# A change to a kernel

A Trainium2 kernel in raw Bass. Each change is traced through the code before it is run; then its result is given, and at the end why.

## The inputs

From the reference program:

~~~python
kernel_name = 'mk_decoder_preln_d1_seqx_r8_5b6403'
~~~

The reference program's inputs, by name, type and shape:

~~~text
x: float32 [32, 128, 128]
ctx_1024: float32 [32, 77, 128]
L0_attn_Wq: float32 [128, 128]
L0_attn_bq: float32 [128]
L0_attn_Wk: float32 [128, 128]
L0_attn_bk: float32 [128]
L0_attn_Wv: float32 [128, 128]
L0_attn_bv: float32 [128]
L0_attn_Wp: float32 [128, 128]
L0_attn_bp: float32 [128]
L0_xattn_Wq: float32 [128, 128]
L0_xattn_bq: float32 [128]
L0_xattn_Wk: float32 [128, 128]
L0_xattn_bk: float32 [128]
L0_xattn_Wv: float32 [128, 128]
L0_xattn_bv: float32 [128]
L0_xattn_Wo: float32 [128, 128]
L0_xattn_bo: float32 [128]
L0_ffn_Wg: float32 [128, 8]
L0_ffn_bg: float32 [8]
L0_ffn_W1: float32 [8, 128, 512]
L0_ffn_b1: float32 [8, 512]
L0_ffn_W2: float32 [8, 512, 128]
L0_ffn_b2: float32 [8, 128]
L0_ffn_gamma: float32 [128]
L0_ffn_beta: float32 [128]
~~~

## The kernel

This version passes the check below. Parts that the changes do not touch are left out, as marked.

~~~python
import concourse.bass as bass
from concourse import mybir
from contextlib import ExitStack
F32 = mybir.dt.float32
F16 = mybir.dt.float16
BF16 = mybir.dt.bfloat16
I32 = mybir.dt.int32
U32 = mybir.dt.uint32
ALU = mybir.AluOpType
ACT = mybir.ActivationFunctionType
AX = mybir.AxisListType
P = 128
SEQS, L, D, LC = 32, 128, 128, 77
H, HD = 16, 8
GS = 4
NG = SEQS // GS
TOK = GS * L
CTOK = GS * LC
NJ, NB = 4, 4
VW = 32
VG = 16
SCALE = 1.0 / 8.0 ** 0.5
EPS = 1e-5
E, HID = 8, 512
NTOK = SEQS * L
TOPK = 2
HC = HID // P
REGION = NTOK + P
ROUND = 8
NT = -(-((NTOK * TOPK) // P + E - 1) // ROUND) * ROUND
# ... lines 31 to 51 stand in the diff
        self.seq = slot - LAG if cross else slot
        self.group, self.i = self.seq // GS, self.seq % GS
        self.keys = LC if cross else L
def steps_of():
    out = []
    for slot in range(SLOTS):
# ... lines 58 to 62 left out
STEPS = steps_of()
NS = len(STEPS)
SELF_STEP = {st.seq: st.at for st in STEPS if not st.cross}
CROSS_STEP = {st.seq: st.at for st in STEPS if st.cross}
def parts_of(st):
    if not st.cross and st.slot < LAG:
        return (0, 1)
    if st.cross and st.slot >= SEQS:
        return (0, 1)
# ... lines 72 to 81 stand in the diff
            if part == 0 and st.cross:
                at = 0
            if at == j and 0 <= g < NG:
                out.append((name, g))
    return out
def places(st, slot, part):
    return st.slot // GS if st.slot % GS == slot and part in parts_of(st) else None
ALL_ITEMS = FIRST_ITEMS + [it for st in STEPS for j in range(NJ) for it in items_at(st, j)]
TAIL_ITEMS = [(name, g) for g in range(NG) for name in ("x3t", "log", "pos") if (name, g) not in ALL_ITEMS]
# ... lines 91 to 94 left out
def decoder_layer(nc, x, ctx_t, w_self, b_self, bp, w_cross, b_cross, bo, wg, bg, w1, b1, w2, b2,
# ... lines 96 to 98 left out
    with stack:
        def sb(name, shape, dt=F32):
            return stack.enter_context(nc.sbuf_tensor(name, shape, dt))
        def pb(name, shape, dt=F32):
            return stack.enter_context(nc.psum_tensor(name, shape, dt))
        def sem(name):
            return stack.enter_context(nc.semaphore(name))
        x_rows = x.rearrange("(g i) l d -> l g i d", i=GS)
        out_rows = out.rearrange("s l d -> l s d")
        routed = nc.dram_tensor("routed", (SPARE + P, PAYW), F32, kind="Internal").ap()
        expert_out = nc.dram_tensor("expert_out", (YROWS + P, D), F32, kind="Internal").ap()
        def parts_in_dram(name, width):
# ... lines 111 to 118 stand in the diff
        bcross = sb("bcross", [P, 3])
        bqk = sb("bqk", [P, 5])
        bqk2 = sb("bqk2", [P, 3])
        cosb = sb("cosb", [P, L])
        sinb = sb("sinb", [P, L])
        onesr = sb("onesr", [P, NB, P], BF16)
        idf = sb("idf", [P, P])
# ... lines 126 to 136 stand in the diff
        ebaser, iota8 = etab[:, 0, :], etab[:, 1, :]
# ... lines 138 to 145 stand in the diff
        rs1 = sb("rs1", [P, GS])
        ve1 = sb("ve1", [P, GS])
        xn1 = sb("xn1", [P, GS, D])
        xc = sb("xc", [P, 2, GS, D])
        xnt = sb("xnt", [P, TOK])
# ... lines 151 to 159 left out
        X1S = 2
        x1 = sb("x1", [P, X1S, D])
        x1c = sb("x1c", [P, RING, D])
        st2 = sb("st2", [P, 2, 6])
# ... lines 164 to 181 stand in the diff
        lg = sb("lg", [P, GS, E])
        top = sb("top", [P, GS, 8])
# ... lines 184 to 194 left out
        slot = sb("slot", [P, GS, E])
# ... lines 196 to 232 left out
        S = [pb(f"S{i}", [P, 512]) for i in range(2)]
        ST = [pb(f"ST{i}", [P, 512]) for i in range(2)]
        AV = pb("AV", [P, 512])
# ... lines 236 to 246 stand in the diff
        s_cb = sem("s_cb")
# ... lines 248 to 255 stand in the diff
        s_ot = sem("s_ot")
        s_w = [sem(f"s_w{i}") for i in range(2)]
        s_wf = [sem(f"s_wf{i}") for i in range(2)]
        s_bvb = sem("s_bvb")
        s_cbp = sem("s_cbp")
        s_raw1 = sem("s_raw1")
# ... lines 262 to 273 left out
        s_xn1 = sem("s_xn1")
        s_parts = sem("s_parts")
        s_x1 = sem("s_x1")
# ... lines 277 to 287 left out
        s_x1c = sem("s_x1c")
        s_none = sem("s_none")
        s_hot = sem("s_hot")
        s_scat = sem("s_scat")
# ... lines 292 to 304 stand in the diff
            eng.compute_val(value)
            eng.wait_ge(s_ready, 1)
# ... lines 307 to 343 left out
        s_fin = sem("s_fin")
# ... lines 345 to 358 stand in the diff
        ) + tuple((bqk2[32 * b:32 * b + 32, :], by_row(b_cross, 3, b)) for b in range(NB)) + tuple(
            (onesr[32 * j:32 * j + 32, :, :], ones_rows[32 * j:32 * j + 32, j, :, :]) for j in range(NJ))
        SET_STEPS = 7
# ... lines 362 to 370 stand in the diff
            sp.dma_start(edges[:, :], tile_edge).then_inc(s_edges, 16)
            def weights(e):
                at = slice(e * HID, (e + 1) * HID)
                sp.dma_start(w1s[:, at], w1[e, :, :]).then_inc(s_wts, 16)
# ... lines 375 to 382 stand in the diff
                sp.dma_start(ctxb[:, :], ctx_t[:, g * CTOK:(g + 1) * CTOK]).then_inc(s_ctx, 16)
            def park(name, dram, parts, g):
                sp.wait_ge(s_rep[name], 16 * 4 * g)
                sp.dma_start(dram.rearrange("h p n -> p h n"), parts).then_inc(s_park[name], 16)
            def spread(name, dram, rows, g, first):
                sp.wait_ge(s_park[name], 16 * (g + 1))
                for c in range(4):
                    h = c // 2 if first else c % 2
                    sp.dma_start(rows[c::4, :, :], dram[h].rearrange("(b i) n -> i b n", b=NB)).then_inc(s_rep[name], 16)
            def rows_q(g):
                sp.wait_ge(s_parts, 2 * g + 1)
                park("q", q_parts, rpart[:, 0, :, :], g)
                spread("q", q_parts, qs[:, g % 2, :, :], g, True)
            def rows_k(g):
                sp.wait_ge(s_parts, 2 * g + 2)
                park("k", k_parts, rpart[:, 1, :, :], g)
                spread("k", k_parts, ks[:, g % 2, :, :], g, False)
            def rows_q2(g):
                sp.wait_ge(s_q2lo, g + 1)
                park("q2", q2_parts, q2part[:, :, :], g)
                spread("q2", q2_parts, q2s[:, g % 2, :, :], g, True)
            def rows_k2(g):
                sp.wait_ge(s_k2lo, g + 1)
                park("k2", k2_parts, k2part[:, :, :], g)
                spread("k2", k2_parts, k2s[:, g % 2, :, :], g, False)
            def keep(g):
                sp.wait_ge(s_xn2, CROSS_STEP[g * GS + GS - 1] + 1)
# ... lines 410 to 432 stand in the diff
            for e in range(E):
                c = sp.value_load(countsi[0:1, e:e + 1], min_val=0, max_val=NTOK)
                sp.dma_start(routed[bass.ds(c + e * REGION, P), :], filler[:, :]).then_inc(s_fill, 16)
            sp.wait_ge(s_fill, 16 * (E + 1))
            sp.wait_ge(s_scat, scat_count(NG - 1))
            sp.wait_ge(s_tab, 1)
# ... lines 439 to 462 left out
        def _(pe):
# ... lines 464 to 484 left out
            def scores(st, p):
                scores_ready(st, p)
                for b in range(NB):
# ... lines 488 to 494 stand in the diff
                if beside:
                    scores_ready(beside, j)
                rows = slice(32 * j, 32 * j + 32)
# ... lines 498 to 511 stand in the diff
                    for pair in range(2):
                        for j in (2 * m, 2 * m + 1):
                            b, c = 2 * pair + second, 2 * (j % 2) + pair
                            at = VW * (st.i * H + NB * j + b) + VG * (1 - second)
# ... lines 516 to 538 stand in the diff
                if c > 1:
                    pe.wait_ge(s_wf[bank], c - 1)
                if name == "xnt":
                    pe.wait_ge(s_xn1, g * GS + GS)
                    for i in range(GS):
                        last = tr(w[:, i * L:(i + 1) * L], xn1[:, i, :], idf[:, :])
                elif name in ("q", "rq", "k", "rk"):
                    fb, fc = item("xnt", g)
                    pe.wait_ge(s_wf[fb], fc)
                    if g == 0:
                        pe.wait_ge(s_perm, 4)
# ... lines 550 to 556 stand in the diff
                        pe.wait_ge(s_perm, 6)
# ... lines 558 to 569 stand in the diff
                    last = mm(w[:, :], wqk2[:, 0, :], x2t[:, :], start=True, stop=True)
                elif name == "x3t":
                    pe.wait_ge(s_xn2, CROSS_STEP[g * GS + GS - 1] + 1)
                    for i in range(GS):
                        last = tr(w[:, i * L:(i + 1) * L], pay[:, g % 2, i, 0, 0:D], idf[:, :])
                elif name == "log":
                    fb, fc = item("x3t", g)
                    pe.wait_ge(s_wf[fb], fc)
                    for i in range(GS):
                        last = mm(w[:, i * E:(i + 1) * E], xn3t[:, i * L:(i + 1) * L], wgs[:, :], start=True, stop=True)
                else:
# ... lines 581 to 584 left out
                    for i in range(1, GS):
                        mm(w[:, i * E:GS * E], onesb[:, :], hb[:, 0:GS - i, :].rearrange("p i e -> p (i e)"),
                           start=False, stop=False)
# ... lines 588 to 622 stand in the diff
            mm(S[0][:, 0:E], onesb[:, :], seenb[:, :], start=True, stop=False)
            for i in range(GS):
                last = mm(S[0][:, 0:E], onesb[:, :], hotb[:, i, :], start=False, stop=(i == GS - 1))
            last.then_inc(s_cnt, 1)
# ... lines 627 to 666 left out
            for n in range(CHUNKS):
                for k in range(TOPK):
                    pe.wait_ge(s_y2[k][n % 4], 16 * (n // 4 + 1))
                    last = mm(SUM[n % 4][:, :], idf[:, :], y2[n % 4][:, k, :], start=False, stop=(k == TOPK - 1))
                last.then_inc(s_add, 1)
# ... lines 672 to 674 left out
        def _(act):
            act.wait_ge(s_ready, 1)
            act.activation(gexp[:, :], half[:, :], ACT.Copy)
            def move(dst, src, s, **kw):
# ... lines 679 to 696 stand in the diff
                    act.wait_ge(s_park["q" if k == 0 else "k"], 16 * g)
                act.activation(rpart[:, k, 0, :], ra[:, k, :], ACT.Copy).then_inc(s_rhi, 1)
            def work(name, g):
                bank, c = item(name, g)
# ... lines 701 to 703 left out
                act.wait_ge(s_w[bank], c)
# ... lines 705 to 718 left out
                elif name == "q2":
                    if g:
                        act.wait_ge(s_park["q2"], 16 * g)
                    act.activation(q2part[:, 0, :], w[:, :], ACT.Identity, bias=bqk2[:, 0:1]).then_inc(s_q2hi, 1)
                elif name == "x3t":
                    move(xn3t[:, :], w[:, :], s_wf[bank])
                    act.activation(pay[:, g % 2, :, 1, 0:D], pay[:, g % 2, :, 0, 0:D], ACT.Copy).then_inc(s_copy, 1)
# ... lines 726 to 752 stand in the diff
                work(name, g)
                if name in ("rq", "rk"):
                    high_part(0, ("rq", "rk").index(name))
# ... lines 756 to 767 stand in the diff
                    gate(g)
            act.activation(onormt[:, 0:GS], half[:, :], ACT.Gelu)
            act.wait_ge(s_tab, 1)
            def turn(m, c, has):
                if has(1):
# ... lines 773 to 777 left out
                    for q in range(HC):
                        last = act.activation(ht[:, k, q, :], S[k][:, q * P:(q + 1) * P], ACT.Gelu,
# ... lines 780 to 789 left out
        def _(dve):
            V = nc.vector
            dve.wait_ge(s_ready, 1)
            def bias_rows():
                dve.wait_ge(s_const, 16 * len(CONSTS))
# ... lines 795 to 829 stand in the diff
                else:
                    dve.wait_ge(s_xfree, st.group + 1)
# ... lines 832 to 841 stand in the diff
                dve.wait_ge(s_raw2, n + 1)
                V.bn_aggr(mv2[:, n % 2, :], st2[:, n % 2, :]).then_inc(s_x1, 1)
            def work(name, g):
                bank, c = item(name, g)
# ... lines 846 to 888 left out
            def mark(g):
                n = 2 * GS
                dve.wait_ge(s_route, g * CHOOSE + n)
                routed_step(g, n + 1, V.tensor_copy(topf[:, :, :], topi[:, :, 0:TOPK]))
                routed_step(g, n + 2, V.tensor_tensor(
                    hot[:, :, :, :], iota8.unsqueeze(1).unsqueeze(1).to_broadcast([P, GS, TOPK, E]),
                    topf[:, :, :].unsqueeze(3).to_broadcast([P, GS, TOPK, E]), ALU.is_equal))
                V.tensor_tensor(hotb[:, :, :], hot[:, :, 0, :], hot[:, :, 1, :], ALU.add).then_inc(s_hot, 1)
                V.tensor_tensor(gap[:, :], top[:, :, 1], top[:, :, 0], ALU.subtract).then_inc(s_gap, 1)
# ... lines 898 to 902 left out
            def place_last():
# ... lines 904 to 909 left out
                bank, c = item("pos", NG - 1)
                dve.wait_ge(s_wf[bank], c)
# ... lines 912 to 914 left out
                dve.wait_ge(s_scat, scat_count(NG - 2))
                V.tensor_copy(dest[:, :, :], destf[:, :, :])
                dve.wait_ge(s_gexp, NG)
# ... lines 918 to 939 stand in the diff
            normed_group(0)
# ... lines 941 to 952 stand in the diff
            for name, g in TAIL_ITEMS:
                if name == "pos":
                    mark(g)
# ... lines 956 to 1044 left out
        def _(pool):
# ... lines 1046 to 1057 left out
            def set_up_later():
# ... lines 1059 to 1061 left out
                G.memset(seen[:, :], 0.0).then_inc(s_none, 1)
                G.memset(pay[:, :, :, :, :], 0.0).then_inc(s_none, 1)
                pool.wait_ge(s_none, 4)
                G.tensor_copy(seenb[:, :], seen[:, :]).then_inc(s_seen, 1)
            def norm_group(g):
                pool.wait_ge(s_st1, g * GS + GS)
                G.tensor_scalar(ve1[:, :], mv1[:, :, 1], EPS, None, ALU.add).then_inc(s_nrm1, 1)
                pool.wait_ge(s_nrm1, g * 2 + 1)
# ... lines 1070 to 1076 stand in the diff
                    bank, c = item(name, g)
                    pool.wait_ge(s_wf[bank], c)
                G.tensor_tensor(ra[:, k, :], ra[:, k, :], rb[:, k, :], ALU.add).then_inc(s_sum, 1)
            def low_part(g, k):
                pool.wait_ge(s_rhi, 2 * g + k + 1)
                G.tensor_tensor(rpart[:, k, 1, :], ra[:, k, :], rpart[:, k, 0, :], ALU.subtract).then_inc(s_parts, 1)
            def norm_instance(st):
                n = st.at
                mean, var = mv2[:, n % 2, 0:1], mv2[:, n % 2, 1:2]
                pool.wait_ge(s_x1, n + 1)
                G.tensor_scalar(ve2[:, :], var, EPS, None, ALU.add).then_inc(s_nrm2, 1)
                pool.wait_ge(s_nrm2, 2 * n + 1)
# ... lines 1089 to 1098 stand in the diff
                        if g == 0:
                            pool.wait_ge(s_none, 4)
                        if g >= 2:
                            pool.wait_ge(s_scat, scat_count(g - 2))
                            pool.wait_ge(s_keep[g % 2], 16 * (g // 2))
                    G.tensor_scalar(pay[:, st.group % 2, st.i, 0, 0:D], x2all[:, st.seq * D:(st.seq + 1) * D], mean, rs2[:, :],
                                    ALU.subtract, ALU.mult).then_inc(s_xn2, 1)
            PLACE = 10
            def place_tokens(g):
# ... lines 1108 to 1133 left out
                G.tensor_copy(dest[:, :, :], destf[:, :, :]).then_inc(s_pay, 1)
                assert n == PLACE
            def scatter(g, some):
                pool.wait_ge(s_pay, g + 1)
                for i in some:
                    for k in range(TOPK):
# ... lines 1140 to 1175 stand in the diff
            pool.wait_ge(s_x1, NS)
            for k in range(2):
                pool.wait_ge(s_keep[k], 16 * NG // 2)
            pool.wait_ge(s_fill, 16 * (E + 1))
            for n in range(CHUNKS):
                r = x2all[:, n * FC * D:(n + 1) * FC * D].rearrange("p (s d) -> p s d", d=D)
                G.tensor_tensor(r, r, betar[:, :].unsqueeze(1).to_broadcast([P, FC, D]), ALU.add).then_inc(s_xb, 1)
# ... lines 1183 to 1209 left out
          "row_id", "tile_edge", "fill")
# ... lines 1211 to 1245 left out
    rows = np.zeros((P, NJ, NB, P), bf16)
# ... lines 1247 to 1271 left out
~~~

## The check

Each version is built for the chip and then run in the instruction-level simulator with its race detector on. The run must end, and the outputs must be finite and agree with the reference within bounds. A version can fail by a data race, a semaphore race, a deadlock, NaN or inf, wrong values, a read of memory that it has not written, or a refusal by the build. The simulator fills memory that was never written with NaN and refuses most reads of bytes that still belong to an earlier tile.

## Change 1, to the kernel above

~~~diff
--- before.py
+++ after.py
@@ -31,21 +31,19 @@
 PAYW = D + 2
 SPARE = E * REGION
 YROWS = TOPK * NTOK
-LAG = 6
-CTXS = 2
+LAG = 10
+AHEAD = 2
+RING = 12
 PERIOD = {
-    (0, 0): [(1, "k2", -1)],
-    (0, 1): [(1, "v2", -1), (3, "x2t", -1)],
-    (1, 0): [(0, "q2", -1), (2, "xnt", 1)],
-    (1, 1): [(0, "q", 1), (2, "rq", 1)],
-    (2, 0): [(0, "k", 1), (2, "rk", 1)],
-    (2, 1): [(1, "v", 1), (3, "x3t", -2)],
-    (3, 0): [(2, "log", -2)],
-    (3, 1): [(1, "pos", -2)],
+    (0, 0): [(0, "q", 1), (1, "rq", 1), (2, "k", 1), (3, "rk", 1)],
+    (0, 1): [(1, "pos", -4), (2, "v", 1)],
+    (1, 1): [(0, "x2t", -1)],
+    (2, 0): [(0, "q2", -1), (2, "k2", -1)],
+    (2, 1): [(1, "v2", -1)],
+    (3, 1): [(0, "x3t", -3), (2, "xnt", 2), (3, "log", -3)],
 }
 SLOTS = SEQS + LAG
-LAST = {SEQS: [(0, "x2t"), (1, "k2"), (2, "q2"), (3, "v2")], SEQS + 1: []}
-FIRST_ITEMS = [(name, 0) for name in ("xnt", "q", "rq", "k", "rk", "v")]
+FIRST_ITEMS = [(name, 0) for name in ("xnt", "q", "rq", "k", "rk", "v")] + [("xnt", 1)]
 class Step:
     def __init__(self, at, slot, cross):
         self.at, self.slot, self.cross = at, slot, cross
@@ -72,10 +70,8 @@
     return (1,) if st.cross else (0,)
 def items_at(st, j):
     out = []
-    if st.slot in LAST:
-        return [(name, NG - 1) for at, name in LAST[st.slot] if at == j]
     for part in parts_of(st):
-        for at, name, ahead in PERIOD[(st.slot % GS, part)]:
+        for at, name, ahead in PERIOD.get((st.slot % GS, part), []):
             g = st.slot // GS + ahead
             if part == 1 and not st.cross:
                 at = NJ - 1
@@ -111,8 +107,8 @@
             return nc.dram_tensor(name, (2, P, width), F16, kind="Internal").ap()
         q_parts, k_parts = parts_in_dram("q_parts", TOK), parts_in_dram("k_parts", TOK)
         q2_parts, k2_parts = parts_in_dram("q2_parts", TOK), parts_in_dram("k2_parts", CTOK)
-        wself = sb("wself", [P, 6, D])
-        wcross = sb("wcross", [P, 4, D])
+        wself = sb("wself", [P, 2, D])
+        wcross = sb("wcross", [P, 2, D])
         wqk = sb("wqk", [P, 4, D])
         wqk2 = sb("wqk2", [P, 2, D])
         bself = sb("bself", [P, 5])
@@ -126,11 +122,8 @@
         idb = sb("idb", [P, P], BF16)
         upperb = sb("upperb", [P, P], BF16)
         onesb = sb("onesb", [P, P], BF16)
-        bprow = sb("bprow", [P, D])
-        borow = sb("borow", [P, D])
         cself = sb("cself", [P, D])
         ccross = sb("ccross", [P, D])
-        bvb = sb("bvb", [P, 2, P])
         wgs = sb("wgs", [P, E])
         bgrow = sb("bgrow", [P, E])
         etab = sb("etab", [P, 2, E])
@@ -138,8 +131,7 @@
         rowid = sb("rowid", [P, SEQS, TOPK], I32)
         half = sb("half", [P, GS])
         free_mark = sb("free_mark", [P, 1])
-        RING = 2 * GS
-        xin = sb("xin", [P, GS, D])
+        xin = sb("xin", [P, 2, GS, D])
         ctxb = sb("ctxb", [P, CTOK])
         st1 = sb("st1", [P, GS, 6])
         mv1 = sb("mv1", [P, GS, 2])
@@ -164,18 +156,20 @@
         mv2 = sb("mv2", [P, 2, 2])
         ve2 = sb("ve2", [P, 1])
         rs2 = sb("rs2", [P, 1])
-        xn2 = sb("xn2", [P, RING, D])
+        xn2 = sb("xn2", [P, 2 * GS, D])
         x2t = sb("x2t", [P, TOK])
         q2part = sb("q2part", [P, 2, TOK], F16)
         q2s = sb("q2s", [P, 2, NB, TOK], F16)
-        nmp = sb("nmp", [P, NJ, 32], BF16)
-        nmt = sb("nmt", [P, P], BF16)
+        nmp = sb("nmp", [P, 2, NJ, 32], BF16)
+        nmt = sb("nmt", [P, 2, P], BF16)
         prob = sb("prob", [P, NJ, NB * L])
         ots = sb("ots", [P, 2 * L])
         rden = sb("rden", [P, H])
         onorm = sb("onorm", [P, H, HD])
         onormt = sb("onormt", [P, L])
         x2all = sb("x2all", [P, SEQS * D])
+        raw = x2all[:, 0:10 * D].rearrange("p (k d) -> p k d", d=D)
+        wraw, wraw2, bprow, borow, bvb = raw[:, 0:4, :], raw[:, 4:6, :], raw[:, 6, :], raw[:, 7, :], raw[:, 8:10, :]
         xn3all = sb("xn3all", [P, SEQS * D])
         xn3t = sb("xn3t", [P, TOK])
         pay = sb("pay", [P, 2, GS, TOPK, PAYW])
@@ -236,11 +230,12 @@
         SM = pb("SM", [P, 512])
         W = [pb(f"W{i}", [P, 512]) for i in range(2)]
         SUM = (S[0], S[1], ST[0], ST[1])
-        SMb = SM[:, 0:64].bitcast(BF16)
+        SUMS = AV[:, 0:2 * L]
+        PROJ, MAXT, TURNED, ROWS = SM[:, 0:D], SM[:, 0:64].bitcast(BF16), SM[:, 0:2 * L], SM[:, 0:L]
         s_ready = sem("s_ready")
         s_first = sem("s_first")
         s_const = sem("s_const")
-        s_x = sem("s_x")
+        s_x = [sem(f"s_xin{i}") for i in range(2)]
         s_ctx = sem("s_ctx")
         s_set = sem("s_set")
         s_perm = sem("s_perm")
@@ -248,8 +243,14 @@
         s_xfree = sem("s_xfree")
         s_S = sem("s_S")
         s_max = sem("s_max")
-        s_sm = sem("s_sm")
-        s_smf = sem("s_smf")
+        s_maxt = sem("s_maxt")
+        s_nmt = sem("s_nmt")
+        s_turned = sem("s_turned")
+        s_onorm = sem("s_onorm")
+        s_rows = sem("s_rows")
+        s_onormt = sem("s_onormt")
+        s_proj = sem("s_proj")
+        s_res = sem("s_res")
         s_st = sem("s_st")
         s_exp = sem("s_exp")
         s_av = sem("s_av")
@@ -292,13 +293,11 @@
         s_out = sem("s_out")
         s_park = {name: sem(f"s_park_{name}") for name in ("q", "k", "q2", "k2")}
         s_rep = {name: sem(f"s_rep_{name}") for name in ("q", "k", "q2", "k2")}
+        WARM = 16
         def row_tile(p):
             return (p + 1) % NJ
-        def sm_count(what, s):
-            if what == "maxima":
-                return 1 if s == 0 else 4 * s - 2
-            c = {"sums": 3, "normed": 4, "projected": 5}[what] + 4 * s
-            return c - 1 if s == NS - 1 else c
+        def near(st, n):
+            return STEPS[st.at + n] if 0 <= st.at + n < NS else None
         def scat_count(g):
             return 16 * (GS * TOPK * (g + 1) + 1)
         def wait_alone(eng, s, value):
@@ -345,14 +344,14 @@
         def by_row(vector, width, b):
             return vector.rearrange("(j b d) n -> b j d n", j=NJ, b=NB)[b]
         FIRST = (
-            (idf[:, :], ident), (wself[:, :, :], w_self), (bself[:, :], b_self), (cosb[:, :], cos_t),
+            (idf[:, :], ident), (wraw, w_self[:, 0:4, :]), (wself[:, :, :], w_self[:, 4:6, :]), (bself[:, :], b_self), (cosb[:, :], cos_t),
             (sinb[:, :], sin_t),
         ) + tuple((bqk[32 * b:32 * b + 32, :], by_row(b_self, 5, b)) for b in range(NB))
         CONSTS = (
-            (idb[:, :], ident_bf), (wcross[:, :, :], w_cross),
+            (idb[:, :], ident_bf), (wraw2, w_cross[:, 0:2, :]), (wcross[:, :, :], w_cross[:, 2:4, :]),
             (bcross[:, :], b_cross), (upperb[:, :], upper), (etab[:, :, :], ebase), (wgs[:, :], wg),
-            (rowid[:, :, :], row_id), (bprow[:, :], bp.partition_broadcast(P)),
-            (borow[:, :], bo.partition_broadcast(P)), (bgrow[:, :], bg.partition_broadcast(P)),
+            (rowid[:, :, :], row_id), (bprow, bp.partition_broadcast(P)),
+            (borow, bo.partition_broadcast(P)), (bgrow[:, :], bg.partition_broadcast(P)),
             (b1s[:, :], b1),
             (b2row[:, :], b2.rearrange("e d -> (e d)").partition_broadcast(P)),
             (gammar[:, :], gamma.partition_broadcast(P)), (betar[:, :], beta.partition_broadcast(P)),
@@ -362,9 +361,10 @@
         block = stack.enter_context(nc.Block())
         @block.sync
         def _(sp):
-            sp.dma_start(xin[:, :, :], x_rows[:, 0, :, :]).then_inc(s_x, 16)
+            sp.dma_start(xin[:, 0, :, :], x_rows[:, 0, :, :]).then_inc(s_x[0], 16)
             for dst, src in FIRST:
                 sp.dma_start(dst, src).then_inc(s_first, 16)
+            sp.dma_start(xin[:, 1, :, :], x_rows[:, 1, :, :]).then_inc(s_x[1], 16)
             for dst, src in CONSTS:
                 sp.dma_start(dst, src).then_inc(s_const, 16)
             sp.dma_start(ctxb[:, :], ctx_t[:, 0:CTOK]).then_inc(s_ctx, 16)
@@ -375,8 +375,8 @@
                 sp.dma_start(w2s[:, at].rearrange("p (c d) -> p c d", d=D),
                              w2[e, :, :].rearrange("(c p) d -> p c d", p=P)).then_inc(s_wts, 16)
             def load_x(g):
-                sp.wait_ge(s_xfree, g)
-                sp.dma_start(xin[:, :, :], x_rows[:, g, :, :]).then_inc(s_x, 16)
+                sp.wait_ge(s_xfree, g - 1)
+                sp.dma_start(xin[:, g % 2, :, :], x_rows[:, g, :, :]).then_inc(s_x[g % 2], 16)
             def load_ctx(g):
                 bank, c = item("v2", g - 1)
                 sp.wait_ge(s_w[bank], c)
@@ -410,23 +410,23 @@
                 at = slice(g * GS * D, (g + 1) * GS * D)
                 sp.dma_start(xn3all[:, at].rearrange("p (i d) -> p i d", d=D), pay[:, g % 2, :, 0, 0:D]).then_inc(s_keep[g % 2], 16)
             rows_q(0)
-            load_x(1)
             rows_k(0)
+            load_x(2)
             for e in range(E):
                 weights(e)
             for p in range(SLOTS // GS + 1):
+                if p + 1 < NG:
+                    rows_q(p + 1)
+                    rows_k(p + 1)
+                if p + 3 < NG:
+                    load_x(p + 3)
                 if 0 <= p - 1 < NG:
+                    rows_q2(p - 1)
                     rows_k2(p - 1)
                     if p < NG:
                         load_ctx(p)
-                    rows_q2(p - 1)
-                if p + 1 < NG:
-                    rows_q(p + 1)
-                    if p + 2 < NG:
-                        load_x(p + 2)
-                    rows_k(p + 1)
-                if 0 <= p - 2 < NG:
-                    keep(p - 2)
+                if 0 <= p - 3 < NG:
+                    keep(p - 3)
             sp.wait_ge(s_scat, 16)
             sp.dma_start(routed[SPARE:SPARE + P, :], filler[:, :]).then_inc(s_fill, 16)
             sp.wait_ge(s_cnti, 1)
@@ -488,7 +488,7 @@
                     score(st, p, b)
             def shifted(st, j, beside=None):
                 if j == 0:
-                    pe.wait_ge(s_smf, sm_count("maxima", st.at))
+                    pe.wait_ge(s_nmt, st.at + 1)
                 c = NJ * st.at + j + 1
                 if c > 2:
                     pe.wait_ge(s_exp, c - 2)
@@ -498,14 +498,16 @@
                 for b in range(NB):
                     o = ST[j % 2][0:st.keys, b * L:(b + 1) * L]
                     q, k = heads_of(st, j, b)
-                    mm(o, onesr[rows, b, 0:st.keys], nmt[rows, :], start=True, stop=False)
+                    mm(o, onesr[rows, b, 0:st.keys], nmt[rows, st.at % 2, :], start=True, stop=False)
                     if beside:
                         score(beside, j, b)
                     last = mm(o, k, q, start=False, stop=True)
                 last.then_inc(s_st, 1)
             def values(st, m):
-                if m == 0 and st.at:
-                    pe.wait_ge(s_ot, st.at)
+                if m == 0:
+                    if st.at:
+                        pe.wait_ge(s_ot, st.at)
+                    dense(3, 2 * L)
                 pe.wait_ge(s_exp, NJ * st.at + 2 * m + 2)
                 v = va2 if st.cross else va
                 for second in range(2):
@@ -516,23 +518,27 @@
                             last = mm(AV[32 * c:32 * c + 32, m * L:(m + 1) * L], v[0:st.keys, st.group % 2, at:at + VW],
                                       prob[0:st.keys, j, b * L:(b + 1) * L], start=(second == 0), stop=(second == 1))
                 last.then_inc(s_av, 1)
-            def small(what, st):
-                c = sm_count(what, st.at)
-                if c > 1:
-                    pe.wait_ge(s_smf, c - 1)
-                if what == "maxima":
-                    pe.wait_ge(s_max, NJ * st.at + NJ)
-                    tr(SMb, nmp[:, :, :].rearrange("p j c -> p (j c)"), idb[:, :]).then_inc(s_sm, 1)
-                elif what == "sums":
-                    pe.wait_ge(s_ot, st.at + 1)
-                    for m in range(2):
-                        last = tr(SM[:, m * L:(m + 1) * L], ots[:, m * L:(m + 1) * L], idf[:, :])
-                    last.then_inc(s_sm, 1)
-                elif what == "normed":
-                    tr(SM[:, 0:L], onorm[:, :, :].rearrange("p h c -> p (h c)"), idf[:, :]).then_inc(s_sm, 1)
+            def maxima_turned(st):
+                pe.wait_ge(s_max, NJ * st.at + NJ)
+                if st.at >= 3:
+                    pe.wait_ge(s_res, st.at - 2)
+                tr(MAXT, nmp[:, st.at % 2, :, :].rearrange("p j c -> p (j c)"), idb[:, :]).then_inc(s_maxt, 1)
+            def sums_turned(st):
+                pe.wait_ge(s_ot, st.at + 1)
+                if st.at + 2 < NS:
+                    pe.wait_ge(s_nmt, st.at + 3)
                 else:
-                    w = wcross[:, 3, :] if st.cross else wself[:, 5, :]
-                    mm(SM[:, 0:D], onormt[:, :], w, start=True, stop=True).then_inc(s_sm, 1)
+                    pe.wait_ge(s_res, st.at)
+                for m in range(2):
+                    last = tr(TURNED[:, m * L:(m + 1) * L], ots[:, m * L:(m + 1) * L], idf[:, :])
+                last.then_inc(s_turned, 1)
+            def rows_turned(st):
+                pe.wait_ge(s_onorm, st.at + 1)
+                tr(ROWS, onorm[:, :, :].rearrange("p h c -> p (h c)"), idf[:, :]).then_inc(s_rows, 1)
+            def projected(st):
+                pe.wait_ge(s_onormt, st.at + 1)
+                w = wcross[:, 1, :] if st.cross else wself[:, 1, :]
+                mm(PROJ, onormt[:, :], w, start=True, stop=True).then_inc(s_proj, 1)
             def work(name, g):
                 bank, c = item(name, g)
                 w = W[bank]
@@ -550,7 +556,7 @@
                     last = mm(w[:, :], wqk[:, ("q", "rq", "k", "rk").index(name), :], xnt[:, :], start=True, stop=True)
                 elif name == "v":
                     for i in range(GS):
-                        last = mm(w[:, i * D:(i + 1) * D], xnt[:, i * L:(i + 1) * L], wself[:, 4, :], start=True, stop=True)
+                        last = mm(w[:, i * D:(i + 1) * D], xnt[:, i * L:(i + 1) * L], wself[:, 0, :], start=True, stop=True)
                 elif name == "k2":
                     pe.wait_ge(s_ctx, g * 16 + 16)
                     if g == 0:
@@ -558,12 +564,12 @@
                     last = mm(w[:, 0:CTOK], wqk2[:, 1, :], ctxb[:, :], start=True, stop=True)
                 elif name == "v2":
                     for i in range(GS):
-                        last = mm(w[0:LC, i * D:(i + 1) * D], ctxb[:, i * LC:(i + 1) * LC], wcross[:, 2, :],
+                        last = mm(w[0:LC, i * D:(i + 1) * D], ctxb[:, i * LC:(i + 1) * LC], wcross[:, 0, :],
                                   start=True, stop=True)
                 elif name == "x2t":
                     pe.wait_ge(s_xn2, SELF_STEP[g * GS + GS - 1] + 1)
                     for i in range(GS):
-                        last = tr(w[:, i * L:(i + 1) * L], xn2[:, (g * GS + i) % RING, :], idf[:, :])
+                        last = tr(w[:, i * L:(i + 1) * L], xn2[:, (g * GS + i) % (2 * GS), :], idf[:, :])
                 elif name == "q2":
                     fb, fc = item("x2t", g)
                     pe.wait_ge(s_wf[fb], fc)
@@ -588,35 +594,53 @@
                     for i in range(GS):
                         last = mm(w[:, i * E:(i + 1) * E], onesb[:, :], seenb[:, :], start=False, stop=(i == GS - 1))
                 last.then_inc(s_w[bank], 1)
-            def step(st, before, after):
+            def dense(n, bank):
+                some = onesr[:, :, :].rearrange("p b c -> p (b c)")[:, 0:512 - bank]
+                for _ in range(n):
+                    mm((AV if bank else ST[0])[:, bank:512], idb[:, :], some, start=True, stop=True)
+            def step(st):
+                after, before, last = near(st, AHEAD), near(st, -1), near(st, -2)
                 for j in range(NJ):
                     shifted(st, j, beside=after if j < NJ - 1 else None)
-                    if before and j < 3:
-                        small(("sums", "normed", "projected")[j], before)
-                    if j == 2:
+                    if j == 0 and last:
+                        projected(last)
+                    if j == 1:
+                        if before:
+                            dense(3, 2 * L)
+                            values(before, 1)
+                        if near(st, 1):
+                            maxima_turned(near(st, 1))
+                    if j == 2 and before:
+                        sums_turned(before)
+                    if j == 3:
                         if after:
                             scores(after, 3)
                         values(st, 0)
+                        if before:
+                            rows_turned(before)
                     for name, g in items_at(st, j):
                         work(name, g)
-                if after:
-                    small("maxima", after)
-                values(st, 1)
             for name, g in FIRST_ITEMS:
                 work(name, g)
             pe.wait_ge(s_const, 16 * len(CONSTS))
             pe.wait_ge(s_bvb, 2)
-            mm(S[0][:, 0:D], bvb[:, 0, :], wself[:, 5, :], start=True, stop=True).then_inc(s_cbp, 1)
-            mm(S[1][:, 0:D], bvb[:, 1, :], wcross[:, 3, :], start=True, stop=True).then_inc(s_cbp, 1)
+            mm(S[0][:, 0:D], bvb[:, 0, :], wself[:, 1, :], start=True, stop=True).then_inc(s_cbp, 1)
+            mm(S[1][:, 0:D], bvb[:, 1, :], wcross[:, 1, :], start=True, stop=True).then_inc(s_cbp, 1)
             pe.wait_ge(s_set, SET_STEPS)
             pe.wait_ge(s_cb, 2)
-            for p in range(NJ):
-                scores(STEPS[0], p)
-            small("maxima", STEPS[0])
+            dense(WARM, 0)
+            for st in STEPS[0:AHEAD]:
+                for p in range(NJ):
+                    scores(st, p)
+                if st.at == 0:
+                    maxima_turned(st)
             for st in STEPS:
-                step(st, STEPS[st.at - 1] if st.at else None, STEPS[st.at + 1] if st.at + 1 < NS else None)
-            for what in ("sums", "normed", "projected"):
-                small(what, STEPS[-1])
+                step(st)
+            projected(STEPS[-2])
+            values(STEPS[-1], 1)
+            sums_turned(STEPS[-1])
+            rows_turned(STEPS[-1])
+            projected(STEPS[-1])
             for name, g in TAIL_ITEMS:
                 work(name, g)
             pe.wait_ge(s_max, NS * NJ)
@@ -679,18 +703,22 @@
                 act.activation(dst, src, ACT.Copy).then_inc(s, 1)
             def exps(st, j):
                 act.wait_ge(s_st, NJ * st.at + j + 1)
-                if st.at:
+                if st.at and j % 2 == 0:
                     act.wait_ge(s_av, 2 * (st.at - 1) + j // 2 + 1)
                 act.activation(prob[0:st.keys, j, :], ST[j % 2][0:st.keys, :], ACT.Exp, scale=SCALE).then_inc(s_exp, 1)
-            def small(what, st):
-                act.wait_ge(s_sm, sm_count(what, st.at))
-                if what == "maxima":
-                    move(nmt[:, :], SMb, s_smf)
-                else:
-                    move(onormt[:, :], SM[:, 0:L], s_smf)
+            def maxima_out(st):
+                act.wait_ge(s_maxt, st.at + 1)
+                move(nmt[:, st.at % 2, :], MAXT, s_nmt)
             def sums_out(st):
                 act.wait_ge(s_av, 2 * st.at + 2)
-                move(ots[:, :], AV[:, 0:2 * L], s_ot)
+                if st.at:
+                    act.wait_ge(s_turned, st.at)
+                move(ots[:, :], SUMS, s_ot)
+            def rows_out(st):
+                act.wait_ge(s_rows, st.at + 1)
+                if st.at:
+                    act.wait_ge(s_proj, st.at)
+                move(onormt[:, :], ROWS, s_onormt)
             def high_part(g, k):
                 act.wait_ge(s_sum, 2 * g + k + 1)
                 if g:
@@ -726,27 +754,29 @@
             def gate(g):
                 act.wait_ge(s_gap, g + 1)
                 act.activation(gexp[:, :], gap[:, :], ACT.Exp).then_inc(s_gexp, 1)
-            def step(st, before, after):
-                if before:
-                    sums_out(before)
+            def step(st):
+                after, before, last = near(st, 1), near(st, -1), near(st, -2)
+                if last:
+                    rows_out(last)
                 for j in range(NJ):
                     exps(st, j)
-                    if j == 1 and before:
-                        small("normed", before)
+                    if j == 1:
+                        if before:
+                            sums_out(before)
+                        if after:
+                            maxima_out(after)
+                    if j == 0 and (p := places(st, 0, 1)) is not None and p + 1 < NG:
+                        high_part(p + 1, 0)
+                    if j == 3 and (p := places(st, 0, 1)) is not None and p + 1 < NG:
+                        high_part(p + 1, 1)
+                    if j == 2 and (p := places(st, 0, 1)) is not None and 0 <= p - 4 < NG:
+                        gate(p - 4)
                     for name, g in items_at(st, j):
                         work(name, g)
-                    if j == 1 and (p := places(st, 2, 0)) is not None and p + 1 < NG:
-                        high_part(p + 1, 0)
-                    if j == 2 and (p := places(st, 2, 1)) is not None and p + 1 < NG:
-                        high_part(p + 1, 1)
-                    if j == 1 and (p := places(st, 3, 1)) is not None and 0 <= p - 2 < NG:
-                        gate(p - 2)
-                if after:
-                    small("maxima", after)
             act.wait_ge(s_first, 16 * len(FIRST))
             for k in range(4):
                 act.activation(wqk[:, k, :].rearrange("p (b j d) -> p b j d", b=NB, j=NJ),
-                               wself[:, k, :].rearrange("p (j b d) -> p b j d", j=NJ, b=NB), ACT.Copy).then_inc(s_perm, 1)
+                               wraw[:, k, :].rearrange("p (j b d) -> p b j d", j=NJ, b=NB), ACT.Copy).then_inc(s_perm, 1)
             for name, g in FIRST_ITEMS:
                 if name == "v":
                     act.wait_ge(s_set, SET_STEPS)
@@ -756,12 +786,13 @@
             act.wait_ge(s_const, 16 * len(CONSTS))
             for k in range(2):
                 act.activation(wqk2[:, k, :].rearrange("p (b j d) -> p b j d", b=NB, j=NJ),
-                               wcross[:, k, :].rearrange("p (j b d) -> p b j d", j=NJ, b=NB), ACT.Copy).then_inc(s_perm, 1)
-            small("maxima", STEPS[0])
+                               wraw2[:, k, :].rearrange("p (j b d) -> p b j d", j=NJ, b=NB), ACT.Copy).then_inc(s_perm, 1)
+            maxima_out(STEPS[0])
             for st in STEPS:
-                step(st, STEPS[st.at - 1] if st.at else None, STEPS[st.at + 1] if st.at + 1 < NS else None)
+                step(st)
+            rows_out(STEPS[-2])
             sums_out(STEPS[-1])
-            small("normed", STEPS[-1])
+            rows_out(STEPS[-1])
             for name, g in TAIL_ITEMS:
                 work(name, g)
                 if name == "log":
@@ -795,35 +826,39 @@
                 V.tensor_scalar(bvb[:, 0, :], idf[:, :], 0.0, bself[:, 4:5], ALU.mult, ALU.add).then_inc(s_bvb, 1)
                 V.tensor_scalar(bvb[:, 1, :], idf[:, :], 0.0, bcross[:, 2:3], ALU.mult, ALU.add).then_inc(s_bvb, 1)
                 dve.wait_ge(s_cbp, 2)
-                V.tensor_tensor(cself[:, :], S[0][:, 0:D], bprow[:, :], ALU.add).then_inc(s_cb, 1)
-                V.tensor_tensor(ccross[:, :], S[1][:, 0:D], borow[:, :], ALU.add).then_inc(s_cb, 1)
+                V.tensor_tensor(cself[:, :], S[0][:, 0:D], bprow, ALU.add).then_inc(s_cb, 1)
+                V.tensor_tensor(ccross[:, :], S[1][:, 0:D], borow, ALU.add).then_inc(s_cb, 1)
             def statistics(g):
-                dve.wait_ge(s_x, g * 16 + 16)
+                dve.wait_ge(s_x[g % 2], (g // 2) * 16 + 16)
                 for i in range(GS):
-                    V.bn_stats(st1[:, i, :], xin[:, i, :]).then_inc(s_raw1, 1)
+                    V.bn_stats(st1[:, i, :], xin[:, g % 2, i, :]).then_inc(s_raw1, 1)
                 dve.wait_ge(s_raw1, g * GS + GS)
                 for i in range(GS):
                     V.bn_aggr(mv1[:, i, :], st1[:, i, :]).then_inc(s_st1, 1)
             def normed_group(g):
                 dve.wait_ge(s_nrm1, g * 2 + 2)
                 for i in range(GS):
-                    V.tensor_scalar(xn1[:, i, :], xin[:, i, :], mv1[:, i, 0:1], rs1[:, i:i + 1],
+                    V.tensor_scalar(xn1[:, i, :], xin[:, g % 2, i, :], mv1[:, i, 0:1], rs1[:, i:i + 1],
                                     ALU.subtract, ALU.mult).then_inc(s_xn1, 1)
             def maxima(st, p):
                 dve.wait_ge(s_S, NJ * st.at + p + 1)
-                V.tensor_reduce(nmp[:, row_tile(p), 0:NB], S[p % 2][:, 0:NB * st.keys].rearrange("p (b k) -> p b k", b=NB),
+                if p == 0 and st.at >= 2:
+                    dve.wait_ge(s_maxt, st.at - 1)
+                V.tensor_reduce(nmp[:, st.at % 2, row_tile(p), 0:NB], S[p % 2][:, 0:NB * st.keys].rearrange("p (b k) -> p b k", b=NB),
                                 AX.X, ALU.max, negate=True).then_inc(s_max, 1)
             def norm_rows(st):
-                dve.wait_ge(s_sm, sm_count("sums", st.at))
-                o = SM[:, 0:2 * L].rearrange("p (h c) -> p h c", c=VG)
+                dve.wait_ge(s_turned, st.at + 1)
+                if st.at:
+                    dve.wait_ge(s_rows, st.at)
+                o = TURNED.rearrange("p (h c) -> p h c", c=VG)
                 V.reciprocal(rden[:, :], o[:, :, HD:HD + 1].rearrange("p h c -> p (h c)")).then_inc(s_rden, 1)
                 dve.wait_ge(s_rden, st.at + 1)
                 V.tensor_tensor(onorm[:, :, :], o[:, :, 0:HD],
-                                rden[:, :].unsqueeze(2).to_broadcast([P, H, HD]), ALU.mult).then_inc(s_smf, 1)
+                                rden[:, :].unsqueeze(2).to_broadcast([P, H, HD]), ALU.mult).then_inc(s_onorm, 1)
             def row_of(st):
                 return x2all[:, st.seq * D:(st.seq + 1) * D] if st.cross else x1[:, st.seq % X1S, :]
             def residual(st):
-                dve.wait_ge(s_sm, sm_count("projected", st.at))
+                dve.wait_ge(s_proj, st.at + 1)
                 if st.cross:
                     dve.wait_ge(s_x1c, st.seq + 1)
                     more = x1c[:, st.seq % RING, :]
@@ -832,10 +867,10 @@
                     if st.seq >= X1S:
                         dve.wait_ge(s_x1c, st.seq - X1S + 1)
                     more = xc[:, st.group % 2, st.i, :]
-                V.tensor_tensor(row_of(st), SM[:, 0:D], more, ALU.add).then_inc(s_smf, 1)
+                V.tensor_tensor(row_of(st), PROJ, more, ALU.add).then_inc(s_res, 1)
             def residual_statistics(st):
                 n = st.at
-                dve.wait_ge(s_smf, sm_count("projected", n))
+                dve.wait_ge(s_res, n + 1)
                 V.bn_stats(st2[:, n % 2, :], row_of(st)).then_inc(s_raw2, 1)
                 if n >= 2:
                     dve.wait_ge(s_xn2, n - 1)
@@ -918,22 +953,23 @@
                 did(V.tensor_scalar(gden[:, :], gexp[:, :], 1.0, None, ALU.add))
                 did(V.reciprocal(pay[:, (NG - 1) % 2, :, 0, D], gden[:, :]))
                 V.tensor_tensor(pay[:, (NG - 1) % 2, :, 1, D], gexp[:, :], pay[:, (NG - 1) % 2, :, 0, D], ALU.mult).then_inc(s_pay, 1)
-            def step(st, before, after):
+            def step(st):
+                after, before, last = near(st, AHEAD), near(st, -1), near(st, -2)
                 for j in range(NJ):
+                    if j == 3 and before:
+                        norm_rows(before)
                     if after:
                         maxima(after, j)
-                    if before and j == 0:
-                        norm_rows(before)
-                    if before and j == 2:
-                        residual(before)
-                    if before and j == 3:
-                        residual_statistics(before)
-                    if j == 1 and (p := places(st, 0, 0)) is not None and p + 1 < NG:
-                        statistics(p + 1)
-                    if j == 2 and (p := places(st, 0, 1)) is not None and p + 1 < NG:
-                        normed_group(p + 1)
-                    if j == len(parts_of(st)) - 1 and (p := places(st, 3, 1)) is not None and 0 <= p - 2 < NG:
-                        mark(p - 2)
+                    if j == 0 and last:
+                        residual(last)
+                    if j == 2 and last:
+                        residual_statistics(last)
+                    if j == 1 and (p := places(st, 2, 0)) is not None and p + 2 < NG:
+                        statistics(p + 2)
+                    if j == 2 and (p := places(st, 3, 0)) is not None and p + 2 < NG:
+                        normed_group(p + 2)
+                    if j == 0 and (p := places(st, 0, 1)) is not None and 0 <= p - 4 < NG:
+                        mark(p - 4)
                     for name, g in items_at(st, j):
                         work(name, g)
             statistics(0)
@@ -941,12 +977,17 @@
             dve.wait_ge(s_first, 16 * len(FIRST))
             for name, g in FIRST_ITEMS:
                 work(name, g)
+            statistics(1)
+            normed_group(1)
             bias_rows()
             dve.wait_ge(s_set, SET_STEPS)
-            for p in range(NJ):
-                maxima(STEPS[0], p)
+            for st in STEPS[0:AHEAD]:
+                for p in range(NJ):
+                    maxima(st, p)
             for st in STEPS:
-                step(st, STEPS[st.at - 1] if st.at else None, STEPS[st.at + 1] if st.at + 1 < NS else None)
+                step(st)
+            residual(STEPS[-2])
+            residual_statistics(STEPS[-2])
             norm_rows(STEPS[-1])
             residual(STEPS[-1])
             residual_statistics(STEPS[-1])
@@ -1070,7 +1111,7 @@
                 G.tensor_tensor(rs1[:, :], ve1[:, :], half[:, :], ALU.pow).then_inc(s_nrm1, 1)
             def add_bias(g):
                 pool.wait_ge(s_xn1, g * GS + GS)
-                G.tensor_tensor(xc[:, g % 2, :, :], xin[:, :, :], cself[:, :].unsqueeze(1).to_broadcast([P, GS, D]),
+                G.tensor_tensor(xc[:, g % 2, :, :], xin[:, g % 2, :, :], cself[:, :].unsqueeze(1).to_broadcast([P, GS, D]),
                                 ALU.add).then_inc(s_xfree, 1)
             def turned(g, k):
                 for name in (("q", "rq"), ("k", "rk"))[k]:
@@ -1089,10 +1130,9 @@
                 G.tensor_tensor(rs2[:, :], ve2[:, :], half[:, 0:1], ALU.pow).then_inc(s_nrm2, 1)
                 pool.wait_ge(s_nrm2, 2 * n + 2)
                 if not st.cross:
-                    at = st.seq % RING
-                    G.tensor_scalar(xn2[:, at, :], x1[:, st.seq % X1S, :], mean, rs2[:, :],
+                    G.tensor_scalar(xn2[:, st.seq % (2 * GS), :], x1[:, st.seq % X1S, :], mean, rs2[:, :],
                                     ALU.subtract, ALU.mult).then_inc(s_xn2, 1)
-                    G.tensor_tensor(x1c[:, at, :], x1[:, st.seq % X1S, :], ccross[:, :], ALU.add).then_inc(s_x1c, 1)
+                    G.tensor_tensor(x1c[:, st.seq % RING, :], x1[:, st.seq % X1S, :], ccross[:, :], ALU.add).then_inc(s_x1c, 1)
                 else:
                     if st.i == 0:
                         g = st.group
@@ -1140,36 +1180,40 @@
                         pool.indirect_dma_start(
                             out=routed, out_offset=bass.IndirectOffsetOnAxis(ap=dest[:, i, k:k + 1].bitcast(U32), axis=0),
                             in_=pay[:, g % 2, i, k, :], in_offset=None, bounds_check=SPARE - 1, oob_is_err=False).then_inc(s_scat, 16)
-            def step(st, before):
+            def step(st):
+                if near(st, -3):
+                    norm_instance(near(st, -3))
+                if (p := places(st, 2, 1)) is not None and p + 2 < NG:
+                    norm_group(p + 2)
+                if (p := places(st, 1, 0)) is not None and p + 1 < NG:
+                    low_part(p + 1, 1)
+                    add_bias(p + 1)
                 if (p := places(st, 0, 0)) is not None and p + 1 < NG:
-                    norm_group(p + 1)
-                if before:
-                    norm_instance(before)
+                    turned(p + 1, 0)
                 if (p := places(st, 0, 1)) is not None and p + 1 < NG:
-                    add_bias(p + 1)
-                if (p := places(st, 1, 1)) is not None and p + 1 < NG:
-                    turned(p + 1, 0)
-                if (p := places(st, 2, 0)) is not None and p + 1 < NG:
                     low_part(p + 1, 0)
                     turned(p + 1, 1)
-                if (p := places(st, 2, 1)) is not None and p + 1 < NG:
-                    low_part(p + 1, 1)
-                if (p := places(st, 3, 1)) is not None and 0 <= p - 2 < NG:
-                    place_tokens(p - 2)
-                if (p := places(st, 0, 0)) is not None and 0 <= p - 3 < NG:
-                    scatter(p - 3, (0, 1))
-                if (p := places(st, 0, 1)) is not None and 0 <= p - 3 < NG:
-                    scatter(p - 3, (2, 3))
+                if (p := places(st, 1, 1)) is not None and 0 <= p - 4 < NG:
+                    place_tokens(p - 4)
+                if (p := places(st, 2, 0)) is not None and 0 <= p - 4 < NG:
+                    scatter(p - 4, (0, 1))
+                if (p := places(st, 3, 0)) is not None and 0 <= p - 4 < NG:
+                    scatter(p - 4, (2, 3))
             norm_group(0)
             set_up()
             for k in range(2):
                 turned(0, k)
                 low_part(0, k)
+            norm_group(1)
             set_up_later()
             pool.wait_ge(s_cb, 2)
             add_bias(0)
             for st in STEPS:
-                step(st, STEPS[st.at - 1] if st.at else None)
+                step(st)
+            norm_instance(STEPS[-3])
+            scatter(NG - 2, (0, 1))
+            norm_instance(STEPS[-2])
+            scatter(NG - 2, (2, 3))
             norm_instance(STEPS[-1])
             pool.wait_ge(s_copy, NG)
             scatter(NG - 1, range(GS))
~~~

### Trace

1. The diff in order.
- Constants: LAG 6→10, AHEAD=2, RING=12, new PERIOD; LAST is removed and ("xnt",1) joins FIRST_ITEMS.
- items_at uses PERIOD.get.
- Buffers: wself and wcross shrink to 2 planes; wraw, wraw2, bprow, borow and bvb become views of x2all columns 0:1280; xin, nmp and nmt get two slots; xn2 stays at 8 rows while x1c takes 12.
- PSUM: SM holds PROJ, MAXT, TURNED and ROWS; AV holds SUMS and a dense target in columns 256:512.
- Semaphores: s_x becomes two; s_sm/s_smf become eight.
- SP: the loads are reordered, load_x(g) waits `s_xfree, g - 1`, keep moves to p-3.
- PE, ACT, DVE and Pool: the pipeline becomes deeper. Scores run two steps ahead, the residual two behind, the norm three behind.

2. Is bank SM safe on PE step st? The PE order is projected(st-2), maxima_turned(st+1), sums_turned(st-1), rows_turned(st-1).
- projected waits `s_onormt, st.at + 1`, so ACT has read ROWS.
- maxima_turned(st+1) waits s_res at st.at-1, which is residual(st-2). At st=2 that is s_res 1, from step 0. At st=1 there is no earlier projection, and shifted(1,0) has waited s_nmt 2.
- sums_turned(st-1) waits `s_nmt, st.at + 3`, that is st+2 in step numbers, so MAXT(st+1) has been read. In the last step the wait is s_res NS-2, which residual(NS-3) supplies. In the tail it is s_res NS-1, from residual(STEPS[-2]).
- rows_turned waits s_onorm, raised by the DVE op that reads TURNED last.
Every writer of SM has its reader's wait.

3. Do the dense matmuls hurt AV or ST? `dense(3, 2 * L)` writes AV[:,256:512] with start=True, which clears the written-bits of the whole bank. In values, m=0 is stopped before dense runs, and m=1 starts afresh, so no open group is cut. ACT reads AV in sums_out only after s_av 2*at+2. The next dense on AV is in values(st,0), behind `s_ot, st.at`. The one in step j==1 precedes values(before,1), which sums_out(before) waits for. WARM writes ST[0] before any score shift and in PE order. Widths are 256 and 512 columns, within the bank.

4. Are prob, nmt, nmp and onorm reused safely? exps(st,0) waits s_av 2*st.at-1, which covers values(before,0) and so planes 0 and 1. exps(st,2) waits 2*st.at, which covers planes 2 and 3. The odd j follow in ACT order. nmt[(st+1)%2] is overwritten after s_maxt, raised behind shifted(st-1) on PE, whose matmuls complete in order. nmp slot at%2 is guarded by `s_maxt, st.at - 1`, and onorm by `s_rows, st.at`. The memset of nmp's unused columns is in lines left out.

5. Is there a cycle? For st=5: ACT rows_out(3) needs rows_turned(3), done in PE step 4 j=3. PE projected(3) needs rows_out(3). DVE residual(3) at j=0 needs projected(3). PE sums_turned(4) needs sums_out(4) at ACT j=1, which needs values(4,1) from PE j=1. norm_rows(4) at DVE j=3 follows. PE x2t(0) falls at j=3 of slot 5 and waits s_xn2 4, from Pool norm_instance(3) at the start of Pool step 6; Pool step 5 does not need PE step 5. No cycle appears here.

6. Is the view on x2all overwritten early? raw covers rows 0..9. The first cross residual is that of slot 10's cross step. ACT's copies from wraw and wraw2 precede its first maxima_out, and the chain through s_nmt, s_st, s_exp and s_proj reaches that residual. bvb is read before s_cbp; bprow and borow are read by the DVE ops that raise s_cb, which PE waits for before the scores. Their DMAs are covered by the full s_first and s_const counts. This view is ordered.

7. Is xin safe? load_x(2) waits s_xfree 1, so add_bias(0) has finished with slot 0, and add_bias waits s_xn1, so DVE has finished too. s_x[0] reaches 32 for g=2, matching `(g // 2) * 16 + 16`. One load per slot is in flight.

8. Is xc safe? It has two slots by group parity. The writer is Pool's add_bias: `G.tensor_tensor(xc[:, g % 2, :, :], xin[:, g % 2, :, :], ...)`. The reader is DVE's residual: `more = xc[:, st.group % 2, st.i, :]`. The reader waits `s_xfree, st.group + 1` for the data. The reverse direction has no semaphore of its own, so it depends on what Pool waited for earlier.
 Pool calls add_bias(p+1) at `places(st, 1, 0)`. Below slot LAG=10 only self steps run, each with parts (0,1). At slot 5, p=1, so add_bias(2) writes all four rows of xc[:,0]. The readers of the old contents are residual(0) to residual(3).

9. Which Pool waits precede add_bias(2)?
- norm_instance(near(st,-3)) is STEPS[2], with `s_x1, n + 1` = 3. That proves residual_statistics(2), not residual(3).
- low_part(2,1) waits s_rhi 6, raised by ACT high_part(2,1) at ACT step 4, j=3. That waits s_sum 6, which leads back to the rk work of step 4, and s_park k.
- add_bias itself waits s_xn1 12, from DVE normed_group(2) in step 3, j=2 (p=0, p+2=2).

10. When does DVE do residual(3)? In step 5 at j=0, `residual(last)` with last = STEPS[3], after maxima(7,0). It waits s_proj 4, raised by PE step 5 projected(3), which needs ACT rows_out(3) at the start of ACT step 5, after high_part(2,1). All of step 9's waits can be met with DVE still at the end of step 4. Could maxima_turned's s_res help? PE step 4 waits s_res 3, which is residual(2) only.

11. So Pool (low_part, then add_bias(2)) and ACT→PE→DVE (rows_out(3), projected(3), residual(3)) run as two branches from the same point, and both touch xc[:,0,3,:]. One writes, the other reads, with no wait joining them. The removed Pool step ran norm_instance(before), the step immediately preceding, before add_bias; that wait went with the move to -3.

12. Does it recur? At slot 9 add_bias(3) writes xc[1] while seq 7 needs residual; Pool has proved step 6 only. Later, with alternating self and cross steps, three steps back from self 4p+1 is at or after self 4p-1, so the order returns. The line order inside steps_of is left out, but slots below LAG have only self steps.

13. Other rings. x1 slot reuse has `s_x1c, st.seq - X1S + 1`. xn2's 8 rows are reused at Pool step 11, after x2t(0) in PE step 5, joined through s_x1. Both hold.

14. Weighing. The SM sharing, the dense matmuls and the x2all view are each closed by a named wait. The unordered pair on xc at slot 5 comes early, and the missing order does not depend on the schedule. The forecast is a data race between Pool's write and DVE's read of xc. If the detector did not see it, stale-versus-new rows could give wrong values instead.

Verdict before the run: it fails with a data race (chance of passing: 16 in 100).

### Result

The version failed with a data race.

~~~text
RaceCondition: Single-core race (core 0)
READ(xc) without proper synchronization with prior op WRITE(xc) which is Pool instruction #52, but this READ is only synchronized with Pool instructions through #46.
Prior Instruction I-13829 :  PL TensorTensor wait:S[s_xn1]>=12 out=[dt.float32@xc_set:[[1024, 128], [1, 512]]] in=[dt.float32@xin_set:[[1024, 128], [1, 512]], dt.float32@cself_set:[[128, 128], [0, 4], [1, 128]]] op=AluOpType.add  update:S[s_xfree]++1
Current Instruction I-11095 : DVE TensorTensor wait:S[s_x1c]>=2 out=[dt.float32@x1_set+128:[[256, 128], [1, 128]]] in=[dt.float32@SM_set:[[512, 128], [1, 128]], dt.float32@xc_set+384:[[1024, 128], [1, 128]]] op=AluOpType.add  update:S[s_res]++1
~~~

## Trying a fix

Step 11 of the trace found this fault. The WRITE(xc), Pool #52, is `add_bias(2)`, which waits `s_xn1` 12. The DVE reader is `residual(3)`, at offset 384 with `s_x1c` 2. Pool needs a wait on `s_res`; step 12's `add_bias(3)` needs the same.

~~~diff
--- before.py
+++ after.py
@@ -1111,4 +1111,6 @@
                 G.tensor_tensor(rs1[:, :], ve1[:, :], half[:, :], ALU.pow).then_inc(s_nrm1, 1)
             def add_bias(g):
+                if g >= 2:
+                    pool.wait_ge(s_res, SELF_STEP[(g - 1) * GS - 1] + 1)
                 pool.wait_ge(s_xn1, g * GS + GS)
                 G.tensor_tensor(xc[:, g % 2, :, :], xin[:, g % 2, :, :], cself[:, :].unsqueeze(1).to_broadcast([P, GS, D]),
~~~

The wait puts `add_bias(2)` behind `residual(3)` and `add_bias(3)` behind `residual(7)`; both reads need only earlier Pool work, so it adds no cycle. A hidden deadlock is likely at slot 35, though: PE's x3t at j=0 waits for the norm of slot 33. Its statistics stand at j=2 on DVE, after maxima that need PE's j=1 and j=2 scores. That outweighs the cure. Chance of passing: 12 in 100.

The patched version deadlocked.

~~~text
DeadlockException: Deadlock detected!
simulate(): machine quiescent with 24 timeline(s) still parked — deadlock:
  core 0 I-12568: parked on SemWait { wait: SyncWait { sync_type: semaphore, id: 110, ant_name: Some("s_S"), wait_mode: sem_ge_imm, wait_value: Some(238), wait_reg: None }, receive_overhead_ns: 7 }
  core 0 I-12570: parked on DeviceAcquire { device: Engine { engine: DVE, component: WAIT_STAGE }, role: OTHER, parts: DeviceParts { mask: 65535, mode: 0 } }
  core 0 I-12572: parked on DeviceAcquire { device: Engine { engine: DVE, component: WAIT_STAGE }, role: OTHER, parts: DeviceParts { mask: 65535, mode: 0 } }
  core 0 I-12574: parked on DeviceAcquire { device: Engine { engine: DVE, component: WAIT_STAGE }, role: OTHER, parts: DeviceParts { mask: 65535, mode: 0 } }
[cut]
~~~

### A second try, on top of the first

The first fault is gone: no race on `xc` is reported, and a deadlock that it hid now shows. The message, which is cut, has DVE waiting for `s_S` 238 = 4*59 + 1 + 1, `maxima` of step 59 (slot 37, likely one cross step per slot from 32), p=1. PE owes it `shifted` j=1 of slot 35. The new PERIOD puts x3t at 0, so PE at j=0 waits `s_xn2` for slot 33, two steps back. Pool's norm of it needs `residual_statistics`, which DVE does at j=2 of slot 35, after `maxima` p=1 and p=2. A repair must put x3t after PE's j=2 scores; slot 39 repeats the case. Entry 2 does so and keeps x3t before xnt and log, so likely every bank and count stays.

~~~diff
--- before.py
+++ after.py
@@ -41,5 +41,5 @@
     (2, 0): [(0, "q2", -1), (2, "k2", -1)],
     (2, 1): [(1, "v2", -1)],
-    (3, 1): [(0, "x3t", -3), (2, "xnt", 2), (3, "log", -3)],
+    (3, 1): [(2, "x3t", -3), (2, "xnt", 2), (3, "log", -3)],
 }
 SLOTS = SEQS + LAG
~~~

With x3t at j=2, PE has issued the scores for slot 37 with p=0 to 2, so DVE reaches `residual_statistics` of slot 33, Pool norms it and PE goes on. Slot 39 closes the same way. The item order is unchanged and log stays at j=3. The risk left is in ACT's and DVE's left-out work and in the tail, where scatters and keeps meet the `pay` slots; it looks moderate. Chance of passing: 77 in 100.

The patched version passed the check.

The pass confirms both cures together; the first run had shown the `xc` race gone with the `s_res` wait alone, while the x3t entry was never run without it. Moving x3t is one repair of the cycle and not the only one, as the second try's "must" suggests: DVE's `residual_statistics` could instead stand ahead of `maxima` p=1, which was not run. Nothing was run on a chip. From `add_bias(4)` on the wait adds no order, since the norm three steps back already proves those reads. The entry also moves x3t to j=2 at slots 15 to 31, where j=0 closed no cycle, so part of the change's early placement is given up.

## Why change 1 failed

The code's buffer reuse decides the race, with the Trainium skill's overview: engines run in parallel and synchronize only through semaphores. A chip could therefore add group 2's rows to sequence 3.

In the earlier kernel `norm_instance(before)` stood ahead of `add_bias`, and at slot 4 it had waited for `s_x1` = 4, which proves `residual(3)`.

The deadlock has its own rule: an engine that waits in mid-step must already have issued all that the awaited work needs from it. The earlier PERIOD had x3t at entry 3, so PE had issued all the scores beside its step before it waited.

The trace in hindsight. Steps 8 to 11 decided the race, and step 12 saw that it comes back at slot 9.

Step 5 tried only slot 5 and so missed the cycle at slot 35, which the first try's run then reported. From slot 32 on there are only cross steps, so two slots back is two steps back.

Steps 4 and 12 name lines left out. The failing run stopped too early to test steps 2, 3, 6 and 13 in full; the patched version's pass agrees with them in the simulator.

To carry over. When a pipeline change moves a consumer later on one engine, recompute for each reused buffer what the refilling engine's remaining waits prove, especially where an earlier call's wait protected the refill. Trace the drain at the end for cycles as well, where steps lie closer together.
